# Moving the high-part copies of the Q/K/V projection phase from the Vector engine to the Scalar engine, and deferring the Tensor engine's waits before attention

A Trainium2 kernel in raw Bass, reviewed for correctness before it was run.

## The reference

~~~python
import numpy as np
import jax
import jax.numpy as jnp
def _softmax(x, axis=-1):
    return jax.nn.softmax(x, axis=axis)
def _gelu(x):
    return jax.nn.gelu(x, approximate=True)
def _silu(x):
    return jax.nn.silu(x)
def _sigmoid(x):
    return jax.nn.sigmoid(x)
def _layernorm(x, axis=-1, eps=1e-05):
    m = jnp.mean(x, axis=axis, keepdims=True)
    v = jnp.var(x, axis=axis, keepdims=True)
    return (x - m) / jnp.sqrt(v + eps)
def _scatter_add(tgt, idx, src, axis=0):
    return tgt.at[idx].add(src)
def _segment_sum(src, seg, n):
    return jax.ops.segment_sum(src, seg, n)
kernel_name = 'mk_seq_preln_d1_jaxref_r8_f33dcc'
def setup_inputs(seed: int=0):
    np.random.seed(seed)
    _w = jnp.asarray
    def _L0_attn_setup():
        import jax, jax.numpy as jnp
        import numpy as np
        D_MODEL = 256
        N_HEADS = 16
        D_HEAD = D_MODEL // N_HEADS
        B, S = (2, 256)
        EPS = 1e-05
        def _mhsa(X, ln_g, ln_b, Wq, bq, Wk, bk, Wv, bv, Wo, bo):
            n_ctx = X.shape[-2]
            mu = jnp.mean(X, axis=-1, keepdims=True)
            var = jnp.mean(jnp.square(X - mu), axis=-1, keepdims=True)
            Xn = (X - mu) * jax.lax.rsqrt(var + EPS) * ln_g + ln_b
            def split_heads(t):
                return t.reshape(t.shape[:-1] + (N_HEADS, D_HEAD)).swapaxes(-2, -3)
            Q = split_heads(Xn @ Wq + bq)
            K = split_heads(Xn @ Wk + bk)
            V = split_heads(Xn @ Wv + bv)
            scores = jnp.einsum('bhqd,bhkd->bhqk', Q, K) / jnp.sqrt(jnp.float32(D_HEAD))
            causal = jnp.tril(jnp.ones((n_ctx, n_ctx), dtype=bool))
            scores = jnp.where(causal, scores, jnp.float32(-jnp.inf))
            A = jax.nn.softmax(scores, axis=-1)
            AV = jnp.einsum('bhqk,bhkd->bhqd', A, V)
            AV = AV.swapaxes(-2, -3).reshape(X.shape[:-1] + (D_MODEL,))
            return AV @ Wo + bo
        key = jax.random.key(seed)
        ks = jax.random.split(key, 10)
        sd = 1.0 / np.sqrt(D_MODEL)
        inp = {'X': jax.random.normal(ks[0], (B, S, D_MODEL), dtype=jnp.float32), 'ln_g': jnp.ones((D_MODEL,), jnp.float32), 'ln_b': jnp.zeros((D_MODEL,), jnp.float32), 'Wq': jax.random.uniform(ks[1], (D_MODEL, D_MODEL), jnp.float32, -sd, sd), 'bq': jax.random.uniform(ks[2], (D_MODEL,), jnp.float32, -sd, sd), 'Wk': jax.random.uniform(ks[3], (D_MODEL, D_MODEL), jnp.float32, -sd, sd), 'bk': jax.random.uniform(ks[4], (D_MODEL,), jnp.float32, -sd, sd), 'Wv': jax.random.uniform(ks[5], (D_MODEL, D_MODEL), jnp.float32, -sd, sd), 'bv': jax.random.uniform(ks[6], (D_MODEL,), jnp.float32, -sd, sd), 'Wo': jax.random.uniform(ks[7], (D_MODEL, D_MODEL), jnp.float32, -sd, sd), 'bo': jax.random.uniform(ks[8], (D_MODEL,), jnp.float32, -sd, sd)}
        return inp
    _L0_attn_in = _L0_attn_setup()
    def _L0_ffn_setup():
        import jax, jax.numpy as jnp
        import numpy as np
        HIDDEN = 256
        INTER = 1024
        SCALE = 64.0
        def fwht(x):
            orig_shape = x.shape
            n = orig_shape[-1]
            x = x.reshape(-1, n)
            h = 1
            while h < n:
                x = x.reshape(-1, n // (2 * h), 2, h)
                a, b = (x[:, :, 0, :], x[:, :, 1, :])
                x = jnp.stack([a + b, a - b], axis=2).reshape(-1, n)
                h *= 2
            return (x / jnp.sqrt(jnp.asarray(n, x.dtype))).reshape(orig_shape)
        key = jax.random.key(seed)
        ks = jax.random.split(key, 8)
        inp = jax.random.normal(ks[0], (4, 256, HIDDEN), dtype=jnp.float32)
        SU_ug = jnp.where(jax.random.bernoulli(ks[1], 0.5, (HIDDEN,)), 1.0, -1.0).astype(jnp.float32)
        SU_dp = jnp.where(jax.random.bernoulli(ks[2], 0.5, (INTER,)), 1.0, -1.0).astype(jnp.float32)
        Wscale_ug = jax.random.uniform(ks[3], (2 * INTER,), jnp.float32, 0.5, 1.5)
        Wscale_dp = jax.random.uniform(ks[4], (HIDDEN,), jnp.float32, 0.5, 1.5)
        W_up = jax.random.normal(ks[5], (INTER, HIDDEN), dtype=jnp.float32) * 0.02
        W_gate = jax.random.normal(ks[6], (INTER, HIDDEN), dtype=jnp.float32) * 0.02
        W_down = jax.random.normal(ks[7], (HIDDEN, INTER), dtype=jnp.float32) * 0.02
        return {'input': inp, 'SU_ug': SU_ug, 'SU_dp': SU_dp, 'Wscale_ug': Wscale_ug, 'Wscale_dp': Wscale_dp, 'W_up': W_up, 'W_gate': W_gate, 'W_down': W_down}
    _L0_ffn_in = _L0_ffn_setup()
    _d = {'L0_attn_X': _L0_attn_in['X'], 'L0_attn_ln_g': _L0_attn_in['ln_g'], 'L0_attn_ln_b': _L0_attn_in['ln_b'], 'L0_attn_Wq': _L0_attn_in['Wq'], 'L0_attn_bq': _L0_attn_in['bq'], 'L0_attn_Wk': _L0_attn_in['Wk'], 'L0_attn_bk': _L0_attn_in['bk'], 'L0_attn_Wv': _L0_attn_in['Wv'], 'L0_attn_bv': _L0_attn_in['bv'], 'L0_attn_Wo': _L0_attn_in['Wo'], 'L0_attn_bo': _L0_attn_in['bo'], 'L0_ffn_SU_ug': _L0_ffn_in['SU_ug'], 'L0_ffn_SU_dp': _L0_ffn_in['SU_dp'], 'L0_ffn_Wscale_ug': _L0_ffn_in['Wscale_ug'], 'L0_ffn_Wscale_dp': _L0_ffn_in['Wscale_dp'], 'L0_ffn_W_up': _L0_ffn_in['W_up'], 'L0_ffn_W_gate': _L0_ffn_in['W_gate'], 'L0_ffn_W_down': _L0_ffn_in['W_down']}
    _x0 = _d['L0_attn_X']
    _d['L0_attn_X'] = jax.random.normal(jax.random.fold_in(jax.random.key(seed), 1), (1, 2048, 256), dtype=_x0.dtype)
    del _x0
    return _d
def reference(L0_attn_X, L0_attn_ln_g, L0_attn_ln_b, L0_attn_Wq, L0_attn_bq, L0_attn_Wk, L0_attn_bk, L0_attn_Wv, L0_attn_bv, L0_attn_Wo, L0_attn_bo, L0_ffn_SU_ug, L0_ffn_SU_dp, L0_ffn_Wscale_ug, L0_ffn_Wscale_dp, L0_ffn_W_up, L0_ffn_W_gate, L0_ffn_W_down):
    def _L0_attn_ref(X, ln_g, ln_b, Wq, bq, Wk, bk, Wv, bv, Wo, bo):
        import jax, jax.numpy as jnp
        import numpy as np
        D_MODEL = 256
        N_HEADS = 16
        D_HEAD = D_MODEL // N_HEADS
        B, S = (2, 256)
        EPS = 1e-05
        def _mhsa(X, ln_g, ln_b, Wq, bq, Wk, bk, Wv, bv, Wo, bo):
            n_ctx = X.shape[-2]
            mu = jnp.mean(X, axis=-1, keepdims=True)
            var = jnp.mean(jnp.square(X - mu), axis=-1, keepdims=True)
            Xn = (X - mu) * jax.lax.rsqrt(var + EPS) * ln_g + ln_b
            def split_heads(t):
                return t.reshape(t.shape[:-1] + (N_HEADS, D_HEAD)).swapaxes(-2, -3)
            Q = split_heads(Xn @ Wq + bq)
            K = split_heads(Xn @ Wk + bk)
            V = split_heads(Xn @ Wv + bv)
            scores = jnp.einsum('bhqd,bhkd->bhqk', Q, K) / jnp.sqrt(jnp.float32(D_HEAD))
            causal = jnp.tril(jnp.ones((n_ctx, n_ctx), dtype=bool))
            scores = jnp.where(causal, scores, jnp.float32(-jnp.inf))
            A = jax.nn.softmax(scores, axis=-1)
            AV = jnp.einsum('bhqk,bhkd->bhqd', A, V)
            AV = AV.swapaxes(-2, -3).reshape(X.shape[:-1] + (D_MODEL,))
            return AV @ Wo + bo
        return _mhsa(X, ln_g, ln_b, Wq, bq, Wk, bk, Wv, bv, Wo, bo)
    def _L0_ffn_ref(input, SU_ug, SU_dp, Wscale_ug, Wscale_dp, W_up, W_gate, W_down):
        import jax, jax.numpy as jnp
        import numpy as np
        HIDDEN = 256
        INTER = 1024
        SCALE = 64.0
        def fwht(x):
            orig_shape = x.shape
            n = orig_shape[-1]
            x = x.reshape(-1, n)
            h = 1
            while h < n:
                x = x.reshape(-1, n // (2 * h), 2, h)
                a, b = (x[:, :, 0, :], x[:, :, 1, :])
                x = jnp.stack([a + b, a - b], axis=2).reshape(-1, n)
                h *= 2
            return (x / jnp.sqrt(jnp.asarray(n, x.dtype))).reshape(orig_shape)
        n = SU_ug.shape[0]
        x = input.reshape(-1, n)
        x = fwht(x * SU_ug) / SCALE
        x_up = x @ W_up.T * (Wscale_ug[:INTER] * SCALE)
        x_gate = x @ W_gate.T * (Wscale_ug[INTER:] * SCALE)
        x = jax.nn.silu(x_gate) * x_up
        x = fwht(x * SU_dp) / SCALE
        x = x @ W_down.T * (Wscale_dp * SCALE)
        return x.reshape(input.shape)
    x = L0_attn_X
    x = x + _L0_attn_ref(_layernorm(x, axis=-1), L0_attn_ln_g, L0_attn_ln_b, L0_attn_Wq, L0_attn_bq, L0_attn_Wk, L0_attn_bk, L0_attn_Wv, L0_attn_bv, L0_attn_Wo, L0_attn_bo)
    x = x + _L0_ffn_ref(_layernorm(x, axis=-1), L0_ffn_SU_ug, L0_ffn_SU_dp, L0_ffn_Wscale_ug, L0_ffn_Wscale_dp, L0_ffn_W_up, L0_ffn_W_gate, L0_ffn_W_down)
    return x
_drawn_inputs = setup_inputs
def setup_inputs(seed=0):
    import zlib
    import numpy as np
    out = dict(_drawn_inputs(seed))
    spreads = {'L0_attn_ln_g': (1.0, 0.6), 'L0_attn_ln_b': (0.0, 0.1)}
    factors = {'L0_attn_Wq': 4.907,
     'L0_attn_bq': 8.0,
     'L0_attn_Wk': 4.881,
     'L0_attn_bk': 8.0,
     'L0_ffn_Wscale_ug': 3.966,
     'L0_ffn_Wscale_dp': 5.517}
    for name, (base, spread) in spreads.items():
        noise = np.random.default_rng([zlib.crc32(name.encode()), seed]).standard_normal(out[name].shape)
        drawn = base * np.exp(spread * noise) if base else spread * noise
        out[name] = jnp.asarray(drawn.astype(out[name].dtype))
    for name, factor in factors.items():
        out[name] = (out[name] * factor).astype(out[name].dtype)
    return out
~~~

## The kernel before

This version passed the check below.

Parts that the change does not touch are left out, as marked.

~~~python
import concourse.bass as bass
from concourse import mybir
from contextlib import ExitStack
SEQ, D, HEADS, INTER = 2048, 256, 16, 1024
P = 128
DH = D // HEADS
TILES = SEQ // P
BW = 512
BLOCKS = SEQ // BW
TPB = BW // P
DC = D // P
IC = INTER // P
HG = 4
GROUPS = HEADS // HG
EPS = 1e-5
START = 1
NEG = -1.0e30
LOWEST = -3.0e38
Q_SLOTS = (0, 0, 0, 1, 1, 2)
K_SLOTS = (0, 1, 2, 0, 1, 0)
SLOTS = len(Q_SLOTS)
ROWS = SLOTS * DH
MROWS = 3
NSLOT = 2 + BLOCKS - 1
PRING = 4
AVLAG = 2
C_G, C_B, C_BQ, C_BK, C_SUG, C_SDP, C_WUG, C_WDP = 0, 2, 4, 6, 8, 10, 18, 34
NCOLS = 36
EH = 2
SRING = 3
TRING = 4 // EH
PREP_ROUNDS = 24
# ... lines 33 to 42 left out
UNITS = sum(TPB * (b + 1) for b in range(BLOCKS))
# ... lines 44 to 47 left out
def plan():
    TO_READER, TO_PE = 0.18, 0.08
# ... lines 50 to 162 left out
ORDER = plan()
S_STEPS = [s for s in ORDER if s[0] in ("max", "rowmaxT", "norm", "oT", "oproj", "x2T")]
T_STEPS = [s for s in ORDER if s[0] in ("exp", "prep")]
S_NO = {s: n for n, s in enumerate(S_STEPS)}
T_NO = {s: n for n, s in enumerate(T_STEPS)}
# ... lines 168 to 171 left out
def build(nc, X, ln_g, ln_b, Wq, bq, Wk, bk, Wv, bv, Wo, bo, SU_ug, SU_dp, Ws_ug, Ws_dp,
          W_up, W_gate, W_down, had, out):
    f32, bf16, f32r = mybir.dt.float32, mybir.dt.bfloat16, mybir.dt.float32r
    ALU = mybir.AluOpType
    ACT = mybir.ActivationFunctionType
    AX = mybir.AxisListType
# ... lines 178 to 180 left out
    with ctx:
        sem_of = {}
        def sem(name):
            sem_of[name] = ctx.enter_context(nc.semaphore(name))
# ... lines 185 to 222 left out
        QA, _ = put("QA", [P, 2, HG, SEQ], bf16, a_ops)
        KA, _ = put("KA", [P, 2, HG, SEQ], bf16, a_ops + 2 * HG * SEQ * 2)
        a_v = area(TILES * D * 4)
        V, _ = put("V", [P, TILES, D], f32, a_v)
        a_vg = area(TILES * HG * 32 * 4)
        VG, _ = put("VG", [P, TILES, HG, 32], f32, a_vg)
        a_pr = area(PRING * HG * BW * 4)
        PR, _ = put("PR", [P, PRING, HG, BW], f32, a_pr)
# ... lines 231 to 233 left out
        O, _ = put("O", [P, TILES, D], f32, a_o)
        WUG = sb("WUG", [P, 2 * IC * D], f32)
        WD = sb("WD", [P, IC * D], f32)
# ... lines 237 to 277 left out
        psS = ctx.enter_context(nc.psum_tensor("psS", [P, SRING, BW], f32))
        psT = ctx.enter_context(nc.psum_tensor("psT", [P, 4, BW], f32))
        psA = ctx.enter_context(nc.psum_tensor("psA", [P, BW], f32))
        psM = psS[:, SRING - 1, :]
        scr = nc.dram_tensor("scr", (2, 3, D, SEQ), bf16, kind="Internal").ap()
# ... lines 283 to 314 left out
        QK_ROUNDS = [(b, w, half) for b in range(BLOCKS) for w in range(2) for half in range(DC)]
# ... lines 316 to 320 left out
        def _(sp):
# ... lines 322 to 348 left out
            def load_ops(g, toks, signal, slots=range(SLOTS)):
                for i in slots:
                    for w, dst, part in ((0, QA, Q_SLOTS[i]), (1, KA, K_SLOTS[i])):
                        src = scr[w, part, g * HG * DH:(g + 1) * HG * DH, toks].rearrange("(h d) n -> d h n", d=DH)
                        sp.dma_start(dst[i * DH:(i + 1) * DH, g % 2, :, toks], src).then_inc(signal, 16)
            def load_block(b, slots):
                if slots[0] == 0:
                    for i in range(3):
                        sp.wait_ge(scr_out[i], 16 * len(QK_ROUNDS[:4 * b + 4][i::3]))
                load_ops(0, slice(b * BW, (b + 1) * BW), ops0_in[b], slots)
            for b in range(BLOCKS):
                for r in range(4 * b, 4 * b + 4):
                    _, w, half = QK_ROUNDS[r]
                    sp.wait_ge(parts_ready, r + 1)
                    sp.dma_start(scr[w, :, half * P:(half + 1) * P, b * BW:(b + 1) * BW]
                                 .rearrange("s f n -> f s n"), parts[:, r % 3, :, :]).then_inc(scr_out[r % 3], 16)
                    if b and r % 4:
                        load_block(b - 1, range(r % 4 * 2 - 2, r % 4 * 2))
            load_block(BLOCKS - 1, range(SLOTS))
            load_ops(1, slice(0, SEQ), ops_in)
            for s in ORDER:
# ... lines 370 to 377 left out
                elif s[0] == "avout" and s[2] == BLOCKS - 1:
# ... lines 379 to 383 left out
                    elif g == GROUPS - 2:
                        sp.dma_start(X1[:, :, :], x_t).then_inc(xre_in, 16)
                        sp.wait_ge(t_read, T_NO["prep", PREP_ROUNDS - 1] + 1)
                        sp.dma_start(wo_raw[:, :, :], Wo.rearrange("(c p) n -> p c n", p=P)).then_inc(wo_in, 16)
            out_t = out.rearrange("a (t p) f -> p (a t) f", p=P)
# ... lines 389 to 393 left out
        def _(pool):
            chain = [0]
            def link(ins):
                chain[0] += 1
                ins.then_inc(pool_link, 1)
# ... lines 399 to 425 left out
            for r in range(len(QK_ROUNDS)):
                if r % 4 == 0 and r < 8:
                    x_rstd(2 + r // 4)
                pool.wait_ge(rest_ready, r + 1)
                nc.gpsimd.tensor_tensor(out=parts[:, r % 3, 2, :], in0=part_rest[:, r % 2, :],
                                        in1=parts[:, r % 3, 1, :], op=ALU.subtract).then_inc(parts_ready, 1)
            def load_vg(g, c):
                src = V[:, c * TPB:(c + 1) * TPB, g * HG * DH:(g + 1) * HG * DH]\
                    .rearrange("p t (h d) -> p t h d", d=DH)
                nc.gpsimd.tensor_copy(VG[:, c * TPB:(c + 1) * TPB, :, 0:DH], src).then_inc(vg_ready, 1)
            for c in range(BLOCKS):
                pool.wait_ge(v_ready, 2 * (c + 1))
                load_vg(0, c)
            def split_max(g, b):
                n = g * BLOCKS + b
                pool.wait_ge(rowmax_ready, n + 1)
                if n >= 2:
                    pool.wait_ge(s_filled, S_NO["rowmaxT", (n - 2) // BLOCKS, (n - 2) % BLOCKS] + 1)
                k = b % 2
                part = [mparts[:, k, :, m, :] for m in range(MROWS)]
                whole, rest = (x[:, k, :].rearrange("p (h t) -> p h t", h=HG) for x in (negmax, mrest))
                link(nc.gpsimd.tensor_copy(part[0], whole))
                link(nc.gpsimd.tensor_tensor(out=rest, in0=whole, in1=part[0], op=ALU.subtract))
                link(nc.gpsimd.tensor_copy(part[1], rest))
                nc.gpsimd.tensor_tensor(out=part[2], in0=rest, in1=part[1],
                                        op=ALU.subtract).then_inc(mparts_ready, 1)
            def rotate_down(n):
                if n < DC:
                    if n == 0:
                        pool.wait_ge(wffn_in, 48)
                        pool.wait_ge(cols_ready, 1)
                        pool.wait_ge(v_proj, TILES // 2)
                    link(nc.gpsimd.tensor_scalar(wd_raw[:, n, :], wd_raw[:, n, :],
                                                 cols[:, C_WDP + n:C_WDP + n + 1],
                                                 float(INTER) ** -0.5, ALU.mult, ALU.mult))
                    return
# ... lines 462 to 467 left out
                if n < DC + 5:
                    link(ins)
                else:
                    ins.then_inc(wd_rot, 1)
# ... lines 472 to 489 left out
                    pool.wait_ge(xre_in, 16)
                    v = X1[:, s[2] * TPB:(s[2] + 1) * TPB, :]
                    nc.gpsimd.tensor_tensor(out=v, in0=v, in1=bo_all[:, :].unsqueeze(1)
                                            .to_broadcast([P, TPB, D]), op=ALU.add).then_inc(xb_ready, 1)
                elif s[0] == "oproj" and s[2]:
                    k = s[1] * TPB
                    pool.wait_ge(var2, s[1] + 1)
                    nc.gpsimd.tensor_tensor(out=rstd[:, k:k + TPB], in0=var_eps[:, k:k + TPB],
                                            in1=halves[:, k:k + TPB], op=ALU.pow).then_inc(rstd2, 1)
        @block.scalar
        def _(act):
            act.sem_inc(h_hi, START)
            act.wait_ge(wa_in, 48)
            nc.scalar.activation(WAh[:, :, :, :], wa_raw[:, :, :, :], ACT.Copy).then_inc(wa_hi, 1)
            act.wait_ge(cols_ready, 1)
            def norm_x(b):
                for c in range(DC):
                    n = b * DC + c
                    act.wait_ge(xT, n + 1)
                    if n >= 2:
                        act.wait_ge(xsplit, n - 1)
                    nc.scalar.activation(xnf[:, n % 2, :], psS[:, n % 2, :], ACT.Identity,
                                         bias=cols[:, C_B + c:C_B + c + 1],
                                         scale=cols[:, C_G + c:C_G + c + 1]).then_inc(xnf_ready, 1)
            norm_x(0)
            for b in range(BLOCKS):
                for r in range(4 * b, 4 * b + 4):
                    if r % 4 == 2 and b + 1 < BLOCKS:
                        norm_x(b + 1)
                    _, w, half = QK_ROUNDS[r]
                    c = (C_BQ, C_BK)[w] + half
                    act.wait_ge(qk_proj, r + 1)
                    if r >= 3:
                        act.wait_ge(scr_out[r % 3], 16 * (r // 3))
                    nc.scalar.activation(parts[:, r % 3, 0, :], psT[:, r % 4, :], ACT.Identity,
                                         bias=cols[:, c:c + 1]).then_inc(part0, 1)
            def prep_out(n):
                q, bank = n % 4, psT[:, T_NO["prep", n] % TRING * EH, :]
                act.wait_ge(t_filled, T_NO["prep", n] + 1)
                if n < 16:
                    c = n // 4 % 2
                    dst, scale = (WT, float(D) ** -0.5) if n < 8 else \
                        (wug, cols[:, C_SUG + c:C_SUG + c + 1])
                    if n == 0:
                        act.wait_ge(v_proj, TILES // 2)
                    nc.scalar.activation(dst[:, c, q * BW:(q + 1) * BW], bank, ACT.Copy,
                                         scale=scale).then_inc(t_read, 1)
                elif n < 20:
                    nc.scalar.activation(WDT[:, 2 * q:2 * q + 2, :].rearrange("p c o -> p (c o)"),
                                         bank, ACT.Copy).then_inc(t_read, 1)
                else:
                    for j in range(2):
                        c = 2 * q + j
                        last = nc.scalar.activation(wd[:, c, :], bank[:, j * D:(j + 1) * D], ACT.Copy,
                                                    scale=cols[:, C_SDP + c:C_SDP + c + 1])
                    last.then_inc(t_read, 1)
            def hi_from_psum(s, done, dst, where):
                act.wait_ge(s_filled, S_NO[s] + 1)
                nc.scalar.activation(dst[:, s[2], where], psS[:, S_NO[s] % SRING, :], ACT.Copy)\
                    .then_inc(done, 1)
            for s in ORDER:
                if s[0] == "prep":
                    prep_out(s[1])
                elif s[0] == "exp":
                    _, g, b, j, h = s
                    u = unit_no(g, b, j)
                    off = max(j - TPB * b, 0) * P
                    slot = T_NO[s] % TRING * EH
                    act.wait_ge(t_filled, T_NO[s] + 1)
                    if h == 0 and u >= PRING:
                        act.wait_ge(av_done, u + 1 - PRING)
                    nc.scalar.activation(PR[:, u % PRING, h:h + EH, off:BW], psT[:, slot:slot + EH, off:BW],
                                         ACT.Exp, scale=float(DH) ** -0.5).then_inc(t_read, 1)
                elif s[0] == "avout":
                    _, g, b = s
                    n = g * BLOCKS + b
                    act.wait_ge(av_done, unit_no(g, b, TPB * (b + 1) - 1) + 1)
                    if n >= 2:
                        act.wait_ge(s_filled, S_NO["norm", (n - 2) // BLOCKS, (n - 2) % BLOCKS] + 1)
                    nc.scalar.activation(avT[:, b % 2, :], psA[:, :], ACT.Copy).then_inc(av_out, 1)
                elif s[0] == "norm" and s[1:] == (GROUPS - 1, 0):
                    act.wait_ge(wo_in, 16)
                    nc.scalar.activation(Woh[:, :, :], wo_raw[:, :, :], ACT.Copy).then_inc(wsplit_hi, 1)
                elif s[0] == "oT":
                    hi_from_psum(s, oT_hi, OTh, slice(0, BW))
# ... lines 575 to 577 left out
            for k in range(IC):
                for c in range(DC):
                    last = nc.scalar.activation(ug_chunk(UGh, c, k), ug_chunk(wug, c, k), ACT.Copy)
                last.then_inc(wsplit_hi, 1)
                if k == 1:
                    nc.scalar.activation(Dh[:, :, :], wd, ACT.Copy).then_inc(wsplit_hi, 1)
            with act.Fori(0, BLOCKS) as b:
                for k in range(IC):
# ... lines 586 to 590 left out
                    nc.scalar.activation(sg[:, k % 2, :], psT[:, 2 * (k % 2), :], ACT.Silu,
                                         scale=cols[:, C_WUG + IC + k:C_WUG + IC + k + 1])\
                        .then_inc(silu_ready, 1)
                    act.wait_ge(h_ready, b * IC + k + 1 + START)
                    if k >= 4:
                        act.wait_ge(down_k, b * IC + k - 3 + START)
                    else:
                        act.wait_ge(down_k, b * IC + START)
                    nc.scalar.activation(Hh[:, k % 4, :], hf[:, k % 2, :], ACT.Copy).then_inc(h_hi, 1)
        @block.vector
        def _(dve):
            for s in (h_ready, y_ready):
                dve.sem_inc(s, START)
            chain = [0]
            def link(ins):
                chain[0] += 1
                ins.then_inc(dve_link, 1)
                dve.wait_ge(dve_link, chain[0])
            def x_stats(b):
                ts = range(b * TPB, (b + 1) * TPB)
                dve.wait_ge(x_in[b], 16)
                for t in ts:
                    last = nc.vector.bn_stats(stats[:, t, :], xin[:, t, :])
                link(last)
                for t in ts:
                    last = nc.vector.bn_aggr(meanvar[:, t, :], stats[:, t, :])
                link(last)
                nc.vector.tensor_scalar(var_eps[:, ts.start:ts.stop], meanvar[:, ts.start:ts.stop, 1],
                                        1.0 + EPS, EPS * EPS, ALU.mult, ALU.add).then_inc(var_ready, 1)
            def x_shift(b):
                ts = slice(b * TPB, (b + 1) * TPB)
                dve.wait_ge(rstd_ready, b + 1)
                link(nc.vector.scalar_tensor_tensor(out=lnshift[:, ts], in0=meanvar[:, ts, 0], scalar=-1.0,
                                                    in1=rstd[:, ts], op0=ALU.mult, op1=ALU.mult))
            def scale_x(b):
                for t in range(b * TPB, (b + 1) * TPB):
                    nc.vector.tensor_scalar(xin[:, t, :], xin[:, t, :], rstd[:, t:t + 1],
                                            lnshift[:, t:t + 1], ALU.mult, ALU.add).then_inc(xh_ready, 1)
            def split_x(b):
                for c in range(DC):
                    n = b * DC + c
                    dve.wait_ge(xnf_ready, n + 1)
                    if b >= 2:
                        dve.wait_ge(v_proj, 2 * (b - 1))
                    link(nc.vector.tensor_copy(XTh[:, b % 2, c, :], xnf[:, n % 2, :]))
                    nc.vector.tensor_tensor(out=XTl[:, b % 2, c, :], in0=xnf[:, n % 2, :],
                                            in1=XTh[:, b % 2, c, :].bitcast(f32),
                                            op=ALU.subtract).then_inc(xsplit, 1)
            x_stats(0)
            x_shift(0)
            scale_x(0)
            dve.wait_ge(wa_hi, 1)
            nc.vector.tensor_tensor(out=WAl[:, :, :, :], in0=wa_raw[:, :, :, :],
                                    in1=WAh[:, :, :, :].bitcast(f32), op=ALU.subtract).then_inc(wa_split, 1)
            x_stats(1)
            dve.wait_ge(rowsT, 1)
            nc.vector.tensor_copy(cols[:, :], psM[:, 0:NCOLS]).then_inc(cols_ready, 1)
            split_x(0)
            dve.wait_ge(bias_in, 32)
            for b in range(BLOCKS):
                if b + 1 < BLOCKS:
                    x_shift(b + 1)
                    scale_x(b + 1)
                if b + 2 < BLOCKS:
                    x_stats(b + 2)
                for r in range(4 * b, 4 * b + 4):
                    if r % 4 == 2 and b + 1 < BLOCKS:
                        split_x(b + 1)
                    _, w, half = QK_ROUNDS[r]
                    c = (C_BQ, C_BK)[w] + half
                    dve.wait_ge(part0, r + 1)
                    if r >= 2:
                        dve.wait_ge(parts_ready, r - 1)
                    nc.vector.scalar_tensor_tensor(out=part_rest[:, r % 2, :], in0=psT[:, r % 4, :],
                                                   scalar=cols[:, c:c + 1], in1=parts[:, r % 3, 0, :],
                                                   op0=ALU.add, op1=ALU.subtract).then_inc(bank_read, 1)
                    dve.wait_ge(bank_read, r + 1)
                    nc.vector.tensor_copy(parts[:, r % 3, 1, :], part_rest[:, r % 2, :])\
                        .then_inc(rest_ready, 1)
                for v in range(2 * b, 2 * b + 2):
                    dve.wait_ge(v_proj, v + 1)
                    bank = (psA, psM)[v % 2]
                    nc.vector.tensor_tensor(out=V[:, 2 * v:2 * v + 2, :],
                                            in0=bank[:, :].rearrange("p (t n) -> p t n", t=2),
                                            in1=bv_all[:, :].unsqueeze(1).to_broadcast([P, 2, D]),
                                            op=ALU.add).then_inc(v_ready, 1)
            dve.wait_ge(consts_ready, 4)
            def reduce_bank(s):
                _, g, i, k = s
                _, heads, _, width, slot = max_jobs(i)[k]
                dve.wait_ge(s_filled, S_NO[s] + 1)
                nc.vector.tensor_reduce(pmax[:, (i // TPB) % 2, i % TPB, heads[0]:heads[-1] + 1, slot],
                                        psS[:, S_NO[s] % SRING, 0:len(heads) * width]
                                        .rearrange("p (h n) -> p h n", n=width),
                                        axis=AX.X, op=ALU.max).then_inc(s_read, 1)
            def block_max(g, b):
                n = g * BLOCKS + b
                dve.wait_ge(s_read, S_NO["max", g, b * TPB + TPB - 1, len(max_jobs(b * TPB + TPB - 1)) - 1] + 1)
                if n >= 2:
                    dve.wait_ge(mparts_ready, n - 1)
# ... lines 691 to 693 left out
            def max_rows(s):
                _, g, b = s
                n = g * BLOCKS + b
                dve.wait_ge(s_filled, S_NO[s] + 1)
                if n >= 2:
                    dve.wait_ge(mrows_in[b % 2], n // 2 * (16 * HG))
                nc.vector.tensor_copy(mrows[:, b % 2, :],
                                      psS[:, S_NO[s] % SRING, :].bitcast(bf16)[0:MROWS * HG * TPB, 0:P])\
                    .then_inc(mrows_ready, 1)
                dve.wait_ge(mrows_ready, n + 1)
                dve.sem_inc(s_read, 1)
            def normalise(s):
                _, g, b = s
                dve.wait_ge(s_filled, S_NO[s] + 1)
                v = psS[:, S_NO[s] % SRING, :].rearrange("p (t h n) -> p t h n", t=TPB, h=HG)
                nc.vector.reciprocal(recip[:, b % 2, :].rearrange("p (t h) -> p t h", t=TPB),
                                     v[:, :, :, DH]).then_inc(recip_ready, 1)
# ... lines 711 to 715 left out
                nc.vector.tensor_tensor(out=o, in0=v[:, :, :, 0:DH], in1=r, op=ALU.mult).then_inc(s_read, 1)
            def lo_from_psum(s, hi_done, dst, hi, where):
                _, b, c = s
                dve.wait_ge(hi_done, b * DC + c + 1)
                nc.vector.tensor_tensor(out=dst[:, c, where], in0=psS[:, S_NO[s] % SRING, :],
                                        in1=hi[:, c, where].bitcast(f32), op=ALU.subtract).then_inc(s_read, 1)
            def residual(s):
                _, b, v = s
                if v == 0:
                    dve.wait_ge(xb_ready, b + 1)
                dve.wait_ge(s_filled, S_NO[s] + 1)
                t = b * TPB + 2 * v
                nc.vector.tensor_tensor(out=X1[:, t:t + 2, :],
                                        in0=psS[:, S_NO[s] % SRING, :].rearrange("p (t n) -> p t n", t=2),
                                        in1=X1[:, t:t + 2, :], op=ALU.add).then_inc(s_read, 1)
                dve.wait_ge(s_read, S_NO[s] + 1)
                for x in range(t, t + 2):
                    last = nc.vector.bn_stats(stats[:, x, :], X1[:, x, :])
                if v == 0:
                    return
                link(last)
                k = b * TPB
                for x in range(k, k + TPB):
                    last = nc.vector.bn_aggr(meanvar[:, x, :], stats[:, x, :])
                link(last)
                nc.vector.tensor_scalar(var_eps[:, k:k + TPB], meanvar[:, k:k + TPB, 1], EPS, None,
                                        ALU.add).then_inc(var2, 1)
            def norm2(b):
                k = b * TPB
                dve.wait_ge(rstd2, b + 1)
                link(nc.vector.scalar_tensor_tensor(out=lnshift[:, k:k + TPB], in0=meanvar[:, k:k + TPB, 0],
                                                    scalar=-1.0, in1=rstd[:, k:k + TPB],
                                                    op0=ALU.mult, op1=ALU.mult))
                if b >= 1:
                    dve.wait_ge(s_filled, S_NO["x2T", b - 1, DC - 1] + 1)
                for t in range(TPB):
                    last = nc.vector.tensor_scalar(xh2[:, t, :], X1[:, k + t, :],
# ... lines 753 to 790 left out
            with dve.Fori(0, BLOCKS) as b:
                for k in range(IC):
# ... lines 793 to 797 left out
                    nc.vector.scalar_tensor_tensor(out=hf[:, k % 2, :], in0=psT[:, 2 * (k % 2) + 1, :],
                                                   scalar=cols[:, C_WUG + k:C_WUG + k + 1],
                                                   in1=sg[:, k % 2, :], op0=ALU.mult,
                                                   op1=ALU.mult).then_inc(h_ready, 1)
                    dve.wait_ge(h_hi, b * IC + k + 1 + START)
                    nc.vector.tensor_tensor(out=Hl[:, k % 4, :], in0=hf[:, k % 2, :],
                                            in1=Hh[:, k % 4, :].bitcast(f32),
                                            op=ALU.subtract).then_inc(h_split, 1)
                dve.wait_ge(y_out, b * 16 + START)
                dve.wait_ge(down_k, b * IC + IC + START)
                for t in range(TPB):
                    nc.vector.tensor_tensor(out=yst[:, t, :], in0=down_bank(t),
                                            in1=X1[:, ds(b * TPB + t, 1), :].rearrange("p a n -> p (a n)"),
                                            op=ALU.add).then_inc(y_ready, 1)
        @block.tensor
        def _(pe):
            pe.sem_inc(down_k, START)
            pe.wait_ge(consts_ready, 2)
            def transpose_x(b):
                pe.wait_ge(xh_ready, TPB * (b + 1))
                for c in range(DC):
                    n = b * DC + c
                    if n >= 2:
                        pe.wait_ge(xnf_ready, n - 1)
                    for t in range(TPB):
                        last = nc.tensor.transpose(psS[:, n % 2, t * P:(t + 1) * P],
                                                   xin[:, b * TPB + t, c * P:(c + 1) * P], identf[:, :])
                    last.then_inc(xT, 1)
            def hilo(bank, lh, ll, rh, rl):
                n = len(lh)
                for c in range(n):
                    for m, (a, x) in enumerate(((lh[c], rh[c]), (lh[c], rl[c]), (ll[c], rh[c]))):
                        last = nc.tensor.matmul(bank, a, x, start=(c == 0 and m == 0),
                                                stop=(c == n - 1 and m == 2))
                return last
            transpose_x(0)
            pe.wait_ge(rows_in, 16 * 8)
            nc.tensor.transpose(psM[:, 0:NCOLS], rows[:, :], identf[0:NCOLS, 0:NCOLS]).then_inc(rowsT, 1)
            pe.wait_ge(wa_split, 1)
            for b in range(BLOCKS):
                pe.wait_ge(xsplit, DC * (b + 1))
                xh = [XTh[:, b % 2, c, :] for c in range(DC)]
                xl = [XTl[:, b % 2, c, :] for c in range(DC)]
                for r in range(4 * b, 4 * b + 4):
                    if r % 4 == 2 and b + 1 < BLOCKS:
                        transpose_x(b + 1)
                    _, w, half = QK_ROUNDS[r]
                    f = slice(half * P, (half + 1) * P)
                    if r >= 4:
                        pe.wait_ge(bank_read, r - 3)
                    hilo(psT[:, r % 4, :], [WAh[:, w, c, f] for c in range(DC)],
                         [WAl[:, w, c, f] for c in range(DC)], xh, xl).then_inc(qk_proj, 1)
                for v in range(2 * b, 2 * b + 2):
                    if v >= 2:
                        pe.wait_ge(v_ready, v - 1)
                    if v == 1:
                        pe.wait_ge(cols_ready, 1)
                    for t in range(2):
                        k = slice(((2 * v + t) % TPB) * P, ((2 * v + t) % TPB + 1) * P)
                        last = hilo((psA, psM)[v % 2][:, t * D:(t + 1) * D],
                                    [XTh[:, b % 2, c, k] for c in range(DC)],
                                    [XTl[:, b % 2, c, k] for c in range(DC)],
                                    [WAh[:, 2, c, :] for c in range(DC)],
                                    [WAl[:, 2, c, :] for c in range(DC)])
                    last.then_inc(v_proj, 1)
            def prep(n):
                q, bank = n % 4, psT[:, T_NO["prep", n] % TRING * EH, :]
                t_slot("prep", n)
                if n < 8:
# ... lines 867 to 872 left out
                elif n < 16:
                    c = (n - 8) // 4
                    if n == 8:
                        pe.wait_ge(hadm_ready, 1)
                        pe.wait_ge(t_read, T_NO["prep", 7] + 1)
                    nc.tensor.matmul(bank, hadp[:, :], WT[:, 0, q * BW:(q + 1) * BW],
                                     start=True, stop=False)
                    last = nc.tensor.matmul(bank, (hadp, hadm)[c][:, :],
                                            WT[:, 1, q * BW:(q + 1) * BW], start=False, stop=True)
                elif n < 20:
                    if n == 16:
                        pe.wait_ge(wd_rot, 1)
                    for j in range(2):
                        for c in range(DC):
                            k = 2 * q + j
                            last = nc.tensor.transpose(bank[:, j * D + c * P:j * D + (c + 1) * P],
                                                       WDx[:, c, k * P:(k + 1) * P], identf[:, :])
                else:
                    pe.wait_ge(t_read, T_NO["prep", n - 4] + 1)
                    last = nc.tensor.matmul(bank, hadp[:, :],
                                            WDT[:, 2 * q:2 * q + 2, :].rearrange("p c o -> p (c o)"),
                                            start=True, stop=True)
                last.then_inc(t_filled, 1)
            def t_slot(*s):
                if T_NO[s] >= TRING:
                    pe.wait_ge(t_read, T_NO[s] - TRING + 1)
            def s_bank(s):
                if S_NO[s] >= SRING:
                    pe.wait_ge(s_read, S_NO[s] - SRING + 1)
                return psS[:, S_NO[s] % SRING, :]
            def max_scores(s):
                _, g, i, k = s
                kind, heads, k0, width, _ = max_jobs(i)[k]
                if g == 0 and k == 0 and i % TPB == 0:
                    pe.wait_ge(ops0_in[i // TPB], 16 * 2 * SLOTS)
                elif i == 0 and k == 0:
                    pe.wait_ge(ops_in, g * (16 * 2 * SLOTS))
                bank = s_bank(s)
                if kind == "diag":
                    nc.tensor.matmul(bank, identb[:, :], mask[:, :, :], start=True, stop=False)
                for m, h in enumerate(heads):
                    last = nc.tensor.matmul(bank[:, m * width:(m + 1) * width],
                                            QA[0:ROWS, g % 2, h, i * P:(i + 1) * P],
                                            KA[0:ROWS, g % 2, h, k0:k0 + width],
                                            start=(kind != "diag"),
                                            stop=(kind != "diag" or m == len(heads) - 1))
                last.then_inc(s_filled, 1)
            def exp_scores(s):
                _, g, b, j, h = s
# ... lines 922 to 925 left out
                for m in range(EH):
                    last = nc.tensor.matmul(
                        psT[:, T_NO[s] % TRING * EH + m, off:BW],
                        KA[0:ROWS + MROWS, g % 2, h + m, j * P:(j + 1) * P],
                        QA[0:ROWS + MROWS, g % 2, h + m, b * BW + off:(b + 1) * BW],
# ... lines 931 to 933 left out
                off = max(j - TPB * b, 0) * P
                if is_diag(b, j):
                    pe.wait_ge(masked, diag_no(g, b, j))
                else:
                    pe.wait_ge(t_read, t_done(g, b, j))
                if j == 0 and g + b:
                    pe.wait_ge(av_out, g * BLOCKS + b)
                if j == TPB * b:
                    pe.wait_ge(vg_ready, g * BLOCKS + b + 1)
                for h in range(HG):
                    last = nc.tensor.matmul(psA[32 * h:32 * h + 32, off:BW], VG[:, j, h, :],
                                            PR[:, unit_no(g, b, j) % PRING, h, off:BW],
                                            start=(j == 0), stop=(j == TPB * (b + 1) - 1))
                last.then_inc(av_done, 1)
            def transposes(s, rows_of, c):
                bank = s_bank(s)
                for t in range(TPB):
                    last = nc.tensor.transpose(bank[:, t * P:(t + 1) * P],
                                               rows_of(t)[:, c * P:(c + 1) * P], identf[:, :])
                last.then_inc(s_filled, 1)
            pe.wait_ge(consts_ready, 4)
            pe.wait_ge(v_ready, TILES // 2)
            pe.wait_ge(bank_read, len(QK_ROUNDS))
            first_exp = True
            for s in ORDER:
                if s[0] == "max":
                    max_scores(s)
                elif s[0] == "rowmaxT":
                    _, g, b = s
                    pe.wait_ge(mparts_ready, g * BLOCKS + b + 1)
                    nc.tensor.transpose(s_bank(s).bitcast(bf16)[0:MROWS * HG * TPB, 0:P],
                                        mparts[:, b % 2, :, :, :].rearrange("p h m t -> p (h m t)"),
                                        identb[:, :]).then_inc(s_filled, 1)
                elif s[0] == "prep":
                    prep(s[1])
                elif s[0] == "exp":
                    if first_exp:
                        pe.wait_ge(ones_in, 16 * 2 * HG)
                        first_exp = False
                    exp_scores(s)
                elif s[0] == "av":
                    product_v(*s[1:])
                elif s[0] == "norm":
                    _, g, b = s
# ... lines 978 to 983 left out
                elif s[0] == "oT":
                    _, b, c = s
                    pe.wait_ge(s_read, S_NO["norm", GROUPS - 1, b] + 1)
                    transposes(s, lambda t: O[:, b * TPB + t, :], c)
                elif s[0] == "oproj":
                    _, b, v = s
                    pe.wait_ge(s_read, S_NO["oT", b, DC - 1] + 1)
                    pe.wait_ge(wsplit, 1)
                    bank = s_bank(s)
# ... lines 993 to 998 left out
                elif s[0] == "x2T":
                    pe.wait_ge(xh2_ready, s[1] + 1)
                    transposes(s, lambda t: xh2[:, t, :], s[2])
            pe.wait_ge(s_read, len(S_STEPS))
            pe.wait_ge(t_read, len(T_STEPS))
            with pe.Fori(0, BLOCKS) as b:
                def down(k):
# ... lines 1006 to 1032 left out
_INS = ["L0_attn_X", "L0_attn_ln_g", "L0_attn_ln_b", "L0_attn_Wq", "L0_attn_bq", "L0_attn_Wk",
# ... lines 1034 to 1036 left out
def kernel(**inputs):
# ... lines 1038 to 1042 left out
    for name in _INS:
        a = np.ascontiguousarray(inputs[name])
        arrays[name] = a
        args.append(nc.dram_tensor(name, a.shape, mybir.dt.from_np(a.dtype), kind="ExternalInput").ap())
# ... lines 1047 to 1050 left out
    args.append(nc.dram_tensor("had", (P, P), mybir.dt.float32, kind="ExternalInput").ap())
    args.append(nc.dram_tensor("out", (1, SEQ, D), mybir.dt.float32, kind="ExternalOutput").ap())
# ... lines 1053 to 1056 left out
~~~

## The change

The projection phase loads the Vector engine heavily, so two of its copies move to the Scalar engine. The normalised transpose is now evaluated twice from PSUM, once into `xnf` and once rounded into `XTh`. The second bf16 part of each Q/K round is written by `part1`, one round behind `part0`. The Tensor engine no longer stops for all of `v_ready` and `bank_read` before attention, but waits for each only at the first step that reuses the banks concerned.

~~~diff
--- before.py
+++ after.py
@@ -507,11 +507,18 @@
                     n = b * DC + c
                     act.wait_ge(xT, n + 1)
                     if n >= 2:
                         act.wait_ge(xsplit, n - 1)
-                    nc.scalar.activation(xnf[:, n % 2, :], psS[:, n % 2, :], ACT.Identity,
-                                         bias=cols[:, C_B + c:C_B + c + 1],
-                                         scale=cols[:, C_G + c:C_G + c + 1]).then_inc(xnf_ready, 1)
+                    if b >= 2:
+                        act.wait_ge(v_proj, 2 * (b - 1))
+                    for dst in (xnf[:, n % 2, :], XTh[:, b % 2, c, :]):
+                        nc.scalar.activation(dst, psS[:, n % 2, :], ACT.Identity,
+                                             bias=cols[:, C_B + c:C_B + c + 1],
+                                             scale=cols[:, C_G + c:C_G + c + 1]).then_inc(xnf_ready, 1)
+            def part1(r):
+                act.wait_ge(bank_read, r + 1)
+                nc.scalar.activation(parts[:, r % 3, 1, :], part_rest[:, r % 2, :], ACT.Copy)\
+                    .then_inc(rest_ready, 1)
             norm_x(0)
             for b in range(BLOCKS):
                 for r in range(4 * b, 4 * b + 4):
                     if r % 4 == 2 and b + 1 < BLOCKS:
@@ -522,8 +529,11 @@
                     if r >= 3:
                         act.wait_ge(scr_out[r % 3], 16 * (r // 3))
                     nc.scalar.activation(parts[:, r % 3, 0, :], psT[:, r % 4, :], ACT.Identity,
                                          bias=cols[:, c:c + 1]).then_inc(part0, 1)
+                    if r:
+                        part1(r - 1)
+            part1(len(QK_ROUNDS) - 1)
             def prep_out(n):
                 q, bank = n % 4, psT[:, T_NO["prep", n] % TRING * EH, :]
                 act.wait_ge(t_filled, T_NO["prep", n] + 1)
                 if n < 16:
@@ -628,12 +638,9 @@
                                             lnshift[:, t:t + 1], ALU.mult, ALU.add).then_inc(xh_ready, 1)
             def split_x(b):
                 for c in range(DC):
                     n = b * DC + c
-                    dve.wait_ge(xnf_ready, n + 1)
-                    if b >= 2:
-                        dve.wait_ge(v_proj, 2 * (b - 1))
-                    link(nc.vector.tensor_copy(XTh[:, b % 2, c, :], xnf[:, n % 2, :]))
+                    dve.wait_ge(xnf_ready, 2 * n + 2)
                     nc.vector.tensor_tensor(out=XTl[:, b % 2, c, :], in0=xnf[:, n % 2, :],
                                             in1=XTh[:, b % 2, c, :].bitcast(f32),
                                             op=ALU.subtract).then_inc(xsplit, 1)
             x_stats(0)
@@ -663,11 +670,8 @@
                         dve.wait_ge(parts_ready, r - 1)
                     nc.vector.scalar_tensor_tensor(out=part_rest[:, r % 2, :], in0=psT[:, r % 4, :],
                                                    scalar=cols[:, c:c + 1], in1=parts[:, r % 3, 0, :],
                                                    op0=ALU.add, op1=ALU.subtract).then_inc(bank_read, 1)
-                    dve.wait_ge(bank_read, r + 1)
-                    nc.vector.tensor_copy(parts[:, r % 3, 1, :], part_rest[:, r % 2, :])\
-                        .then_inc(rest_ready, 1)
                 for v in range(2 * b, 2 * b + 2):
                     dve.wait_ge(v_proj, v + 1)
                     bank = (psA, psM)[v % 2]
                     nc.vector.tensor_tensor(out=V[:, 2 * v:2 * v + 2, :],
@@ -817,9 +821,9 @@
                 pe.wait_ge(xh_ready, TPB * (b + 1))
                 for c in range(DC):
                     n = b * DC + c
                     if n >= 2:
-                        pe.wait_ge(xnf_ready, n - 1)
+                        pe.wait_ge(xnf_ready, 2 * n - 2)
                     for t in range(TPB):
                         last = nc.tensor.transpose(psS[:, n % 2, t * P:(t + 1) * P],
                                                    xin[:, b * TPB + t, c * P:(c + 1) * P], identf[:, :])
                     last.then_inc(xT, 1)
@@ -893,11 +897,15 @@
                                             WDT[:, 2 * q:2 * q + 2, :].rearrange("p c o -> p (c o)"),
                                             start=True, stop=True)
                 last.then_inc(t_filled, 1)
             def t_slot(*s):
+                if T_NO[s] == 0:
+                    pe.wait_ge(bank_read, len(QK_ROUNDS))
                 if T_NO[s] >= TRING:
                     pe.wait_ge(t_read, T_NO[s] - TRING + 1)
             def s_bank(s):
+                if S_NO[s] == SRING - 1:
+                    pe.wait_ge(v_ready, TILES // 2)
                 if S_NO[s] >= SRING:
                     pe.wait_ge(s_read, S_NO[s] - SRING + 1)
                 return psS[:, S_NO[s] % SRING, :]
             def max_scores(s):
@@ -951,10 +959,8 @@
                     last = nc.tensor.transpose(bank[:, t * P:(t + 1) * P],
                                                rows_of(t)[:, c * P:(c + 1) * P], identf[:, :])
                 last.then_inc(s_filled, 1)
             pe.wait_ge(consts_ready, 4)
-            pe.wait_ge(v_ready, TILES // 2)
-            pe.wait_ge(bank_read, len(QK_ROUNDS))
             first_exp = True
             for s in ORDER:
                 if s[0] == "max":
                     max_scores(s)
~~~

## The check

The check is the build for the chip, then a run in the instruction-level simulator with its race detector on. The run must end, and the outputs must be finite and agree with the reference within bounds. The ways it can end:

A. it passes
B. a data race: two accesses to the same memory (SBUF, PSUM or DRAM) that nothing orders, a PSUM bank conflict among them
C. a semaphore race: a wait that different increments can meet, or an increment or clear that is not ordered with a wait and can change what the wait sees
D. deadlock or hang: instructions wait on each other for ever, whether the build finds the cycle, the simulator stops, or the run times out
E. NaN or inf turns up in an output or on the way
F. wrong values: finite, but they differ from the reference by more than the check allows
G. a read of memory that was never written or still holds another tile's data, or an access out of bounds
H. the build refuses the kernel: no space, an operand or instruction that the hardware rules do not allow, or a check of the builder such as low-precision accumulation
I. the chip stops the program with an error

## The review, before the run

**`xnf_ready` counts.** `norm_x` now increments it twice per `n`, so both writes of `n` are done at 2n+2. DVE waits `2 * n + 2`. PE, before overwriting `psS[:, n % 2]`, waits `2 * n - 2`, which is 2((n-2)+1), so both reads of transpose n-2 are done. Only ACT increments it, in program order. Each visible wait was rescaled.

**`XTh`, new writer ACT.**
- It is reused at b >= 2. PE's reads for block b-2 end with v product 2(b-2)+1, so `act.wait_ge(v_proj, 2 * (b - 1))` covers them.
- DVE's read of the old slot is n-4, and ACT waits `xsplit, n - 1`.
- PE reads the new data after `xsplit >= DC*(b+1)`. DVE reaches that only after `xnf_ready` 2n+2, so the ACT write is ordered.
- `XTl` lost its direct `v_proj` wait. ACT's wait reaches DVE through `xnf_ready`, and DVE's own V additions for block b-2 already waited on it.
- At the first block, ACT has passed `cols_ready`, which follows DVE's last read of `wa_raw`.

**`parts` and `part_rest`.**
- `part1(r)` waits `bank_read, r + 1`, so `part_rest` is written. Pool waits `rest_ready` and is ordered behind both DVE and ACT.
- DVE rewrites `part_rest[r % 2]` after `parts_ready, r - 1`. Pool's r-2 implies `part1(r-2)` has read it.
- `parts[:, r % 3, 1, :]` is free because ACT waited `scr_out[r % 3]` before `part0(r)`, which precedes `part1(r)`.
- `parts_ready` still follows all three writes, so the DMA out is ordered.
- `part1` runs for r = 0..14 inside the loop and 15 after it: 16 increments for Pool's 16 waits.

**Deadlock.** `part1` lags one round.
- At r=3 ACT needs DMA 0, hence `part1(0)`, which ran after `part0(1)`. In general it needs `part1(r-3)`, and `part1(r-2)` is already issued.
- DVE's round r-1 needs `parts_ready` r-2, hence `part1(r-3)`.
- Pool's `x_rstd(3)` sits before its round 4, after `rest_ready` 4, which is `part1(3)` behind `part0(4)`. That needs `xsplit` 4 and `bank_read` 1, both already produced.
- `norm_x(b+1)` now precedes `part1(4b+1)`. It needs `xT`, older `xsplit` counts and `v_proj` 2b, none of which depends on that `part1`. DVE's `split_x(b+1)` needs only `norm_x`. No cycle appears.

**Deferred PE waits.**
- `psT`: every ring use starts with T step 0, where `t_slot` waits `bank_read` 16. That also covers ACT's `part0` reads, since DVE waits `part0` first.
- `psS[0]` and `psS[1]`: their last readers are ACT's n=6,7. PE waited `xsplit` 8, which needs `xnf_ready` 16.
- `psM` is ring bank 2, first taken at S step 2, where `s_bank` waits `v_ready` 8.
- `psA` has no wait of its own for the first product. The first `av` needs an exponential, which needs a row maximum over four tiles of max jobs. S step 2 is therefore earlier in PE order, and `v_ready` 8 is satisfied.
- PE may now fill banks 0 and 1 while DVE reads `psA` and `psM`. These are different banks, so the collision rule on the Trainium skill's PSUM page is not touched.

**Numerics and rules.** `XTh` holds the rounded value of the same affine expression, and `XTl` subtracts the stored `XTh`. ACT already writes such rounded operands (`WAh`, `UGh`). The bf16 part keeps its remainder, since Pool subtracts the stored part.

**Least trusted place.** SBUF overlays made by `put` are partly unseen. As the body of `plan()` is left out, a `prep` step might now run before `v_ready` 8, and `prep_out(0)` might then write `WT` earlier. It has its own `act.wait_ge(v_proj, TILES // 2)`, which covers PE's operands and, through `xsplit`, DVE's splits. Only DVE's V additions would then lose ordering there; they read PSUM and `bv_all` and write `V`, which is still live for `load_vg`. Exponentials into `PR` still follow both deferred waits. The unseen start of `exp_scores` must call `t_slot`, as ring reuse already required.

A 0.87, B 0.06, C 0.01, D 0.02, E 0.005, F 0.01, G 0.01, H 0.01, I 0.005.

Forecast: A

## The result

The version passed the check.

## Which parts matter

Each of these was run through the same check:

- the change without its part at lines 632 to 669 (from `dve.wait_ge(xnf_ready, n + 1)`) of the kernel before: failed with a data race ("RaceCondition: Single-core race (core 0) / WRITE(XTh_80) without proper synchronization with prior op WRITE(XTh_80) which is Activation instruction #3, but this WRITE is only synchronized with Activation instructions through #2. / Prior Instruction I-790 : ACT Activation out=[dt.float32r@XTh_80_set:[[2048, 128], [1, 512]]] in=[dt.float32@psS_set:[[1536, 128], [1, 512]], dt.float32@cols_55_set+2:[[36, 128], [1, 1]], dt.float32@cols_55_set:[[36, 128], [1, 1]], 0] func=ActivationFunctionType.Identity  update:S[xnf_ready]++1")
- the change without its part at lines 900 to 956 (from `if S_NO[s] >= SRING:`) of the kernel before: passed the check

## Why

The full version ran to its end under the race detector with values in bounds. That settles ordering and numerics in the simulator for this input. Below is what carries each risky place, and which runs reach it.

**`XTh` changes writer.** The loop `for dst in (xnf[:, n % 2, :], XTh[:, b % 2, c, :])` makes ACT signal `xnf_ready` twice per `n`. The first signal covers `xnf`, the second `XTh`. DVE therefore waits `dve.wait_ge(xnf_ready, 2 * n + 2)` before subtracting.

The run without the change at lines 632 to 669 shows what that part carries. There DVE kept `n + 1` and its own `tensor_copy` into `XTh`. At `n = 0` the value 1 is met by the `xnf` write alone.

The tool reported a write of `XTh` unsynchronised with "Activation instruction #3", ordered only "through #2". Counting activations in ACT's code gives `WAh`, `xnf` at `n = 0`, `XTh` at `n = 0`, so #3 is the first `XTh` write. That run put back both DVE copies and the old wait. It does not separate them, nor does it test the old wait with the copy removed.

**Reuse of `XTh`.** At `b >= 2` ACT waits `act.wait_ge(v_proj, 2 * (b - 1))`, the count reached by the last V product of block `b - 2`. DVE's last read of that slot is `n - 4`, covered by `act.wait_ge(xsplit, n - 1)`. DVE's `XTl` write gets the `v_proj` ordering through `xnf_ready`.

**`psS[0]` and `psS[1]` during the projections.** ACT now reads each transpose twice. PE waits `pe.wait_ge(xnf_ready, 2 * n - 2)`, which at `n = 2` is 2: both reads of transpose 0. Left at `n - 1` it would be 1, which proves only the first read. PE's earlier `pe.wait_ge(xsplit, DC * (b + 1))` covers both reads all the same, since DVE's splits wait `xnf_ready` at `2 * n + 2`, so by the code the old value on PE alone would not have raced here (not run).

**`parts` and `part_rest`.** `part1(r)` waits `bank_read, r + 1`. It writes slot `r % 3`, whose `scr_out` wait already stood before `part0(r)`. Rounds 0 to 14 run in the loop and round 15 in `part1(len(QK_ROUNDS) - 1)`, so Pool's 16 waits meet 16 increments. Without that last call Pool would wait for a 16th increment that never comes (not run).

**Progress.** In ACT's order `part0(r)` precedes `part1(r - 1)`. DVE's round `r` needs `parts_ready` at `r - 1`, so `part1(r - 2)`, which ACT issues before `part0(r)`. ACT's round `r` needs the DMA of round `r - 3`, so `part1(r - 3)`, which is earlier still. None of these waits points forward.

**The deferred PE waits.**
- `psT` is first reused at T step 0, where `t_slot` waits `bank_read` 16. DVE's reads follow `part0`, so ACT's reads are covered too.
- `psM` is `psS[:, SRING - 1, :]`, bank 2, first taken at S step 2, where `s_bank` waits `v_ready` 8.
- `psA` has no own wait at the first product. PE passes S step 2 earlier, which carries it. Pool's loop over `load_vg(0, c)` also waits up to `v_ready` 8 and stands ahead of any `split_max`, whose `mparts_ready` PE's `rowmaxT` waits for. The row maximum of a block needs max jobs on four tiles, but `plan()` is partly left out, so the passing run closes this one.

The run without lines 900 to 956 put both early waits back, dropped the `s_bank` wait and kept the one in `t_slot`. It passed, so this part is not needed for correctness. It says nothing on whether the `s_bank` wait is needed once the early waits are gone: removing only that wait was not run.

**Numerics.** `XTl` subtracts the stored `XTh` from `xnf`, and Pool subtracts the stored bf16 part. The remainder thus matches whatever rounding ACT applied. Whether the change is faster is not shown.

## On a chip

The Trainium skill's PSUM page says two engines on one bank and quadrant at once raise an error and mostly corrupt data; by the code, the accesses that may newly overlap lie in different banks. Whether ACT on a chip rounds into the float32r `XTh` and the bf16 part as the simulator does rests on nothing shown; the subtraction of the stored part is what makes the code tolerant of it.

## The review in hindsight

The forecast of A was right. The deciding step was recounting `xnf_ready` as two increments per `n` and checking both waits, `2 * n + 2` on DVE and `2 * n - 2` on PE. The `XTh` handover rests on the DVE wait; what the PE wait guards is also covered by PE's `xsplit` wait. The run with the DVE part left out raced on exactly the `XTh` handover the review listed.

The review also found the link that has no wait of its own, `psA` behind S step 2 in PE order, and gave a dependency that carries it. That argument leaned on a step order that is partly left out, and the run confirmed the outcome. The largest doubt went to SBUF overlays that are not printed, which was reasonable and came to nothing.

## What to carry to other kernels

When one semaphore starts counting two instructions per trip, recompute every wait on it and ask which of the two a given value proves. The run with the old wait and the old DVE copy back in place raced because value 1 covered `xnf` but not `XTh`. When a copy moves to another engine, remove the old writer in the same edit. When a blanket wait is replaced by waits at first reuse, list every bank and buffer it guarded and find, for each, the later instruction that now carries the order.
